# Conditioned normalised attention with output projection and residual, then a GRU

A Trainium2 kernel in raw Bass, and a series of changes to it. Each change is traced through the code, then its result is given.

The first part loops over `NP` head groups: the tensor engine puts scores in banks 0 to 3, the vector and scalar engines take `maxima` and `exps`, and the tensor engine transposes `P`, multiplies by `V` and applies the output projection through banks 4 to 7. The second part is a recurrence over `T` steps, handled in pairs; pair `pr` keeps its gate sums in columns 256:512 of banks `2 * (pr % 2)` and `2 * (pr % 2) + 1`, named `gb`. The scalar engine's `seed` copies the biases `Bc` there, then `x_group` adds input products and the step's matmuls add recurrent products with `start=False`. The scalar engine computes the gates by `ACT.Tanh`, the vector engine forms the new `h` and turns it for the next step, and GpSimd adds the residual into `outG`. All order between engines comes from explicit semaphores such as `s_sd`, `s_sum`, `s_w`, `s_h` and `s_hc`.

## The inputs

The reference program's inputs, by name, type and shape:

~~~text
x: float32 [16, 256, 512]
cond_2048: float32 [16, 512]
L0_cond_W_emb: float32 [512, 1024]
L0_cond_b_emb: float32 [1024]
L0_cond_g_norm: float32 [512]
L0_cond_W_qkv: float32 [512, 1536]
L0_cond_g_q: float32 [32]
L0_cond_g_k: float32 [32]
L0_cond_W_out: float32 [512, 512]
L1_cond_W_ih: float32 [512, 1536]
L1_cond_W_hh: float32 [512, 1536]
L1_cond_b_ih: float32 [1536]
L1_cond_b_hh: float32 [1536]
~~~

## The kernel

This version passes the check below. Parts that the changes do not touch are left out, as marked.

~~~python
from contextlib import ExitStack
import concourse.bass as bass
from concourse import mybir
F32 = mybir.dt.float32
F32R = mybir.dt.float32r
BF16 = mybir.dt.bfloat16
ALU = mybir.AluOpType
ACT = mybir.ActivationFunctionType
AXX = mybir.AxisListType.X
NB = 16
T = 256
D = 512
NH = 16
DH = 32
KC = 4
ST = 8
NT = T // ST
NU = NB * 8
NP = NU // 2
EPS = 1e-6
ADDR = 16512
SPACE = 212832
PASS = [("project", 0, 1, 0), ("rows", 1, 0)]
# ... lines 24 to 38 left out
BANK = {p: 6 if p[0] in ("project", "out") else 7 for p in PASS}
EMPTIED = {}
# ... lines 41 to 44 left out
NPR = T // 2
XG = [(q, c) for q in range(2) for c in range(KC)]
def nth(b, i, g):
    return 4 * b + 2 * (1 - g) + i
def normed(k):
    return k + 1 if k < 2 else k
def cond_resid_kernel(nc, x, cond, W_emb, b_emb, g_norm, W_qkv, g_q, g_k, W_out, W_ih, W_hh, b_ih, b_hh, out):
    xscr = nc.dram_tensor("xscr", [T, NB, D], F32, kind="Internal").ap()
    kscr = nc.dram_tensor("kscr", [T, D], F32, kind="Internal").ap()
    qscr = nc.dram_tensor("qscr", [T // 2, D], F32, kind="Internal").ap()
    xblk = nc.dram_tensor("xblk", [T, NB, D], F32, kind="Internal").ap()
    with ExitStack() as ctx:
        arena = ctx.enter_context(nc.sbuf_tensor("arena", [128, SPACE // 4], F32))
        base = [ADDR]
        def sb(name, shape, dt=F32):
            n = 2 if dt == BF16 else 4
            for k in shape[1:]:
                n *= k
            h = nc.alloc_sbuf_tensor_at(name, shape, dt, offset=base[0])
            base[0] += (n + 31) // 32 * 32
            assert base[0] <= ADDR + SPACE, name
            return h[:]
# ... lines 67 to 86 left out
        rTs = sb("rTs", [128, 2, 256])
        Bc = sb("Bc", [128, 4, 128])
        Bt = sb("Bt", [128, 2, 128])
        hG = sb("hG", [128, 2, 128])
# ... lines 91 to 97 left out
        P = sb("P", [128, 4, 4, T])
# ... lines 99 to 125 left out
        V = sb("V", [128, 2, 2, D])
# ... lines 127 to 129 left out
        PT = sb("PT", [128, 2, 4, 2, 128])
# ... lines 131 to 140 left out
        E = sb("E", [128, NB])
# ... lines 142 to 144 left out
        base[0] = a_w
        whh = sb("whh", [128, KC, 3 * D])
        x1g = [sb(f"x1g{e}", [128, ST // 2, 128]) for e in range(2)]
        x1n0 = sb("x1n0", [128, D])
        assert base[0] <= a_wi
        base[0] = a_qk
        x1T = sb("x1T", [128, 2, 4, KC, 32])
        assert base[0] <= a_xb
        base[0] = a_V
        outG = sb("outG", [128, 2, ST, 128])
        assert base[0] <= a_sq
        base[0] = a_P
        v_rz, v_v, v_w, v_n, v_c, v_h = (sb(f"v{k}", [128, 2, 128 if k == 0 else 64]) for k in range(6))
        base[0] = a_sq
        x1n1 = sb("x1n1", [128, D])
        x1n = [x1n0, x1n1]
        assert base[0] <= a_P
        ps = ctx.enter_context(nc.psum_tensor("ps", [128, 8, 512], F32))
        pS = [ps[:, 0:4, T * e:T * e + T] for e in range(2)]
        pP = ps[:, 4:6, :].rearrange("p a (j k t) -> p (a j) k t", j=2, k=2)
        pO, pR = ps[:, 5, 0:256], ps[:, 7, 0:256]
        pM = ps[:, 7, :]
        pss = ps[:, 6, 0:2 * KC * NB].rearrange("p (m b) -> p m b", b=NB)
        whg = whh.rearrange("p c (g n) -> p c g n", g=3)
        gb = [[ps[:, 2 * e + q, 256:512] for q in range(2)] for e in range(2)]
        wig = wih.rearrange("p c (g n) -> p c g n", g=3)
        def sem(name):
            return ctx.enter_context(nc.semaphore(name))
        s_x, s_lcd, s_lc, s_lwo, s_bl = (sem(n) for n in ("x", "cond", "consts", "wout", "biases"))
        s_xr = [sem("xres0"), sem("xres1")]
        s_lwe = [sem(f"wemb{c}") for c in range(KC)]
        s_lw = {g: sem(f"wqkv{g}") for g in range(3)}
        s_id, s_cT, s_cTs, s_vn, s_vT, s_cp, s_cd, s_ca, s_ss, s_aff, s_ws, s_wsd, s_woh, s_wi, s_bias = (
            sem(n) for n in ("ident", "cond_turned", "cond_kept", "consts_turned", "consts_kept", "cond_proj", "cond_low", "cond_high", "ss", "aff", "wq_high",
                             "wq_low", "wo_high", "wo_low", "bias_sum"))
        s_ssx, s_rx, s_xs, s_xT, s_xn, s_xh, s_xlo, s_xl0 = (
            sem(n) for n in ("x_squares", "x_rsqrt", "x_scaled", "x_turned", "x_affine", "x_high", "x_low", "x_low_first"))
        s_qkv, s_sq, s_red, s_rq, s_nrm, s_qT, s_v = (
            sem(n) for n in ("projected", "squared", "reduced", "rsqrt", "normed", "turned", "v_kept"))
        s_S, s_mx, s_ex, s_ri, s_rb, s_P, s_pa, s_pd, s_rT, s_pv, s_o, s_oh, s_ol, s_op = (
            sem(n) for n in ("scores", "maxima", "exps", "recips", "recips_wide", "p_turned", "p_low", "p_high", "recips_turned",
                             "pv", "o", "o_high", "o_low", "out_proj"))
        s_ev = {k: sem(f"bank{k}_empty") for k in (6, 7)}
        s_gs, s_xsq, s_ssp, s_sums, s_xs2, s_xt, s_xa = (
            sem(n) for n in ("ones_by_32", "x_block_squares", "x_block_sums", "x_sums", "x_block_scaled", "x_blocks_turned", "x_block_affine"))
        s_qk0 = [sem("q_kept0"), sem("k_kept0")]
        s_xh0, s_r11, s_raw0, s_mx0 = (sem(n) for n in ("first_x_high", "second_rows", "q_raw0", "maxima_unscaled"))
        s_xo = [sem("x1_out0"), sem("x1_out1")]
        s_xb = [sem("x1_blocks_out0"), sem("x1_blocks_out1")]
        s_hz, s_b0, s_lwh, s_lwi = (sem(n) for n in ("h_cleared", "h0_load", "whh", "wih"))
        s_1T, s_1k, s_1c, s_xd, s_sd = (
            sem(n) for n in ("first_x1_turned", "first_x1_kept", "x1_blocks_turned", "x1_tile_used", "seeded"))
        s_xl, s_xg, s_out = ([sem(f"{n}{e}") for e in range(2)] for n in ("x1_load", "x1_rows_load", "h_out"))
        s_ks, s_kl, s_kt, s_qs, s_ql, s_qt, s_q1 = (
            sem(n) for n in ("k_out", "k_blocks_in", "k_blocks_turned", "q_out", "q_blocks_in", "q_blocks_turned", "q_scaled"))
        s_x1 = sem("second_x")
        s_wl = sem("wo_low_parts")
        s_last = sem("last_og")
        s_xf = sem("first_x1_load")
        s_sum = [sem("sum0"), sem("sum1")]
        s_tr, s_u, s_w, s_n, s_d, s_h, s_hc, s_hs, s_og = (
            sem(n) for n in ("rz", "rn", "pre_n", "n", "parts_h", "h", "h_turned", "h_shifted", "og"))
        def emptied(eng, piece):
            eng.wait_ge(s_ev[BANK[piece]], EMPTIED[piece])
        def window(t):
            return hTO[:, :, 16:48] if t % 2 == 0 else hTE[:, :, 0:32]
        def turned(t):
            return hTE[:, :, 16:48] if t % 2 == 0 else hTO[:, :, 0:32]
        block = ctx.enter_context(nc.Block())
        @block.sync
        def _(sp):
            xb_v = xblk.rearrange("(t s) b d -> t (s b) d", s=ST)
            x_j = xscr.rearrange("(t r s) b (j f) -> t j (s b) r f", r=ST // 2, s=2, j=4)
            def load_x(b):
# ... lines 219 to 230 left out
            def store_k(n, i):
                sp.wait_ge(s_nrm, normed(nth(n, i, 1)))
                sp.dma_start(kscr[128 * i:128 * i + 128, :], kx[:, i, :]).then_inc(s_ks, 16)
            def load_k(n):
                sp.wait_ge(s_ks, 32 * n)
                for j in range(4):
                    sp.dma_start(kx[32 * j:32 * j + 32].rearrange("p i (u f) -> p (i u) f", u=4),
                                 kscr[:, 128 * j:128 * j + 128].rearrange("(u t) f -> t u f", t=32)).then_inc(s_kl, 16)
            def store_q(n):
                sp.wait_ge(s_nrm, normed(nth(n, 1, 0)))
                sp.dma_start(qscr, raw[:, 1, :]).then_inc(s_qs, 16)
            def load_q(n):
                sp.wait_ge(s_qs, 16 * n)
                for j in range(4):
                    sp.dma_start(raw[32 * j:32 * j + 32, 1, :].rearrange("p (u f) -> p u f", u=4),
                                 qscr[:, 128 * j:128 * j + 128].rearrange("(u t) f -> t u f", t=32)).then_inc(s_ql, 16)
            def load_residual(b, i):
                if b:
                    emptied(sp, ("out", b - 1, i))
                sp.dma_start(xres[i], x[b, 128 * i:128 * i + 128, :]).then_inc(s_xr[i], 16)
            def store_x1(b, i):
                emptied(sp, ("out", b, i))
                sp.dma_start(xscr[128 * i:128 * i + 128, b, :], x1s[i]).then_inc(s_xo[i], 16)
            def load_whh(j, k):
                g = (k + 2) % 3
                sp.dma_start(whh[32 * j:32 * j + 32, :, k * D:k * D + D],
                             W_hh[128 * j:128 * j + 128, g * D:g * D + D].rearrange("(c f) n -> f c n", c=KC)).then_inc(s_lwh, 16)
            def store_blocks(b, i):
                emptied(sp, ("out", b, i))
                for a in range(4):
                    sp.dma_start(xblk[128 * i:128 * i + 128, b, 128 * a:128 * a + 128].rearrange("t (c k) -> t c k", c=KC),
                                 x1s[i].rearrange("p (c a k) -> p a c k", c=KC, a=4)[:, a]).then_inc(s_xb[i], 16)
            def load_x1():
                sp.wait_ge(s_xo[0], 16 * (NB - 1))
                for k in range(ST):
                    sp.dma_start(x1n0[NB * k:NB * k + NB - 1, :], xscr[k, 0:NB - 1, :]).then_inc(s_xf, 16)
# ... lines 267 to 275 left out
            def load_gx(tt, j):
                sp.dma_start(x1g[tt % 2][32 * j:32 * j + 32], x_j[tt, j]).then_inc(s_xg[tt % 2], 16)
            def load_w(g):
                sp.dma_start(wstage[:, :, g * D:(g + 1) * D],
                             W_qkv[:, g * D:(g + 1) * D].rearrange("(c p) n -> p c n", p=128)).then_inc(s_lw[g], 16)
# ... lines 281 to 356 left out
            def rows(tt, j, k):
                return outG[32 * j + 16 * k:32 * j + 16 * k + 16, tt % 2].rearrange("p (r s) f -> p s r f", s=2)[:, k]
            def store_h(tt, j):
                sp.wait_ge(s_og, ST * (tt + 1))
                for k in range(2):
                    sp.dma_start(o_v[tt, j, k], rows(tt, j, k)).then_inc(s_out[tt % 2], 16)
            def store_most(j):
                for k in range(2):
                    n = ST // 2 - k
                    sp.dma_start(o_v[NT - 1, j, k, :, 0:n, :], rows(NT - 1, j, k)[:, 0:n, :]).then_inc(s_out[(NT - 1) % 2], 16)
            for t in range(T):
                tt, s = t // ST, t % ST
                if t:
                    sp.wait_ge(s_og, t)
                if tt and s < 4:
                    store_h(tt - 1, s)
# ... lines 373 to 391 left out
        def _(pe):
            def bank_free(piece):
                if EMPTIED[piece] > 1:
                    pe.wait_ge(s_ev[BANK[piece]], EMPTIED[piece] - 1)
                else:
                    pe.wait_ge(s_aff, 2)
# ... lines 398 to 421 left out
            def first_product(i, g, bank, *parts):
                for part in parts:
                    for c in range(KC):
                        first_term(i, g, bank, part, c)
# ... lines 426 to 441 left out
            def warm(n, bank=2):
                for _ in range(n):
                    pe.transpose(ps[:, bank, 0:128], ident, ident)
# ... lines 445 to 454 left out
            def scores(p):
# ... lines 456 to 469 left out
                for e in range(2):
                    for j in range(4):
                        q = slice(32 * j, 32 * j + 32)
                        last = pe.matmul(pS[e][:, j, :], qT[b % 2][q, i, c + e, :], kT[b % 2][q, :, c + e, :],
                                         start=True, stop=True)
                last.then_inc(s_S, 1)
            def turn_p(U):
                p, e = U // 2, U % 2
# ... lines 478 to 481 left out
                for j in range(4):
# ... lines 483 to 488 left out
                    for k in range(2):
                        last = pe.transpose(pP[:, j, k, :], P[:, U % 4, j, 128 * k:128 * k + 128], ident)
                    if j % 2:
                        last.then_inc(s_P, 1)
            def times_v(p):
                b, c = p // 4, 2 * (p % 2)
                pe.wait_ge(s_pa, 2 * p + 2)
                pe.wait_ge(s_pd, 2 * p + 2)
                if p % 4 == 0 and b:
                    emptied(pe, ("project", b, 0, 2))
                    emptied(pe, ("project", b, 1, 2))
                for e in range(2):
                    for k in range(2):
                        for j in range(4):
                            h = 4 * (c + e) + j
                            last = pe.matmul(pO[32 * j:32 * j + 32, 128 * e:128 * e + 128], V[:, b % 2, k, 32 * h:32 * h + 32],
                                             PT[:, e, j, k, :], start=(k == 0), stop=(k == 1))
                last.then_inc(s_pv, 1)
            def turn_recips(p):
                bank_free(("recips", p))
                pe.wait_ge(s_rb, p + 1)
                for e in range(2):
                    last = pe.transpose(pR[:, 128 * e:128 * e + 128], rB[:, e, :], ident)
                last.then_inc(s_rT, 1)
            def out_proj(b, i, between=None):
# ... lines 514 to 519 left out
                    if c == KC - 1 and between:
                        between()
                    for k, (op, wp) in enumerate(((oh, wo_h), (ol, wo_h), (oh, wo_l))):
                        last = pe.matmul(ps[:, bank, :], op[:, c, m], wp[:, c, :], start=(c == 0 and k == 0),
                                         stop=(c == KC - 1 and k == 2))
                last.then_inc(s_op, 1)
            def turn_first_x1(bank):
                v = bank.rearrange("p (c t) -> p c t", c=KC)
                pe.wait_ge(s_xf, 16 * (ST + 1))
                for c in range(KC):
                    last = pe.transpose(v[:, c, :], x1n[0][:, 128 * c:128 * c + 128], ident)
                last.then_inc(s_1T, 1)
            def x_group(pr, q, c):
                tt, r = pr // 4, pr % 4
                if (q, c) == (0, 0):
                    pe.wait_ge(s_sd, pr + 1)
                    if pr == 0:
                        pe.wait_ge(s_1k, 1)
                        pe.wait_ge(s_lwi, 48)
                    elif r == 0:
                        pe.wait_ge(s_1c, tt)
                for j in range(4):
                    last = pe.matmul(gb[pr % 2][q][32 * j:32 * j + 32, 64:256], x1T[:, tt % 2, r, c, :],
                                     wig[:, c, :, 128 * j + 64 * q:128 * j + 64 * q + 64],
                                     start=False, stop=False, skip_group_check=True)
                if r == 3 and (q, c) == (1, KC - 1):
                    last.then_inc(s_xd, 1)
            pe.wait_ge(s_id, 2)
            warm(14)
            pe.wait_ge(s_lcd, 16)
            for c in range(KC):
                last = pe.transpose(pM[:, NB * c:NB * c + NB], cnat[:, 128 * c:128 * c + 128], ident[0:NB, 0:NB])
            last.then_inc(s_cT, 1)
            warm(18)
            pe.wait_ge(s_cTs, 1)
            x_transpose(0, 0, 0)
            x_transpose(0, 1, 1)
            for c in range(KC):
                pe.wait_ge(s_lwe[c], 16)
                for h in range(2):
                    last = pe.matmul(ps[32 * c:32 * c + 32, 4 + h, :], condT[:, c, :], wemb[:, c, D * h:D * h + D],
                                     start=True, stop=True)
                    if c == KC - 1:
                        last.then_inc(s_cp, 1)
            warm(6)
            pe.wait_ge(s_lc, 64)
            pe.transpose(pM[:, 128:142], vnat, ident[0:14, 0:14]).then_inc(s_vn, 1)
            pe.wait_ge(s_cTs, 3)
            for m in range(2 * KC):
                if m % KC == 0:
                    pe.wait_ge((s_cd, s_ca)[m // KC], 1)
                last = pe.matmul(pss[:, m, :], V[:, 1, m // KC, 128 * (m % KC):128 * (m % KC) + 128], E, start=True, stop=True)
            last.then_inc(s_ss, 1)
            warm(14)
# ... lines 574 to 588 left out
            def sums(m, bank):
                if m == 2:
                    pe.wait_ge(s_gs, 4)
                pe.wait_ge(s_ssp, m - 1)
                pe.matmul(ps[:, bank, 0:8], Gs, ssp, start=True, stop=True).then_inc(s_sums, 1)
            def passed(piece, between=None):
                kind, *a = piece
                bank_free(piece)
                if kind == "project":
                    project(*a, BANK[piece], between and (lambda: passed(between)))
                elif kind == "turn":
                    turn(*a, BANK[piece])
                elif kind == "rows":
                    x_transpose(*a, BANK[piece])
                elif kind == "sums":
                    sums(*a, BANK[piece])
                else:
                    out_proj(*a, between and (lambda: passed(between)))
# ... lines 607 to 612 left out
            for p in range(NP):
                if p + 1 < NP:
                    scores(p + 1)
                turn_p(2 * p)
                turn_recips(p)
                for e, (piece, within, behind) in enumerate(slots(p)):
                    if e:
                        turn_p(2 * p + 1)
                    if piece:
                        passed(piece, within)
                    elif within:
                        passed(within)
                    if behind:
                        passed(behind)
                if p == NP - 1:
                    turn_first_x1(ps[:, 6, :])
                times_v(p)
            emptied(pe, ("out", NB - 1, 0))
            emptied(pe, ("recips", NP - 1))
            for q, c in XG:
                x_group(0, q, c)
            passed(("out", NB - 1, 1))
            for t in range(T):
                h, e = window(t), t // 2 % 2
                for q, c in ((0, 0), (0, 1), (1, 0), (0, 2), (0, 3), (1, 1), (1, 2), (1, 3)):
                    if (q, c) == (0, 0):
                        pe.wait_ge(s_hc, 2 * t if t else 1)
                        if t == 0:
                            pe.wait_ge(s_lwh, 192)
                    elif (q, c) == (0, 2) and t:
                        pe.wait_ge(s_hc, 2 * t + 1)
                    for j in range(4):
                        last = pe.matmul(gb[e][q][32 * j:32 * j + 32, 0:192], h[:, c, :],
                                         whg[:, c, :, 128 * j + 64 * q:128 * j + 64 * q + 64],
                                         start=False, stop=(c == KC - 1), skip_group_check=True)
                    if c == KC - 1:
                        last.then_inc(s_sum[q], 1)
                if t // 2 + 1 < NPR:
                    for q, c in XG[KC * (t % 2):KC * (t % 2) + KC]:
                        x_group(t // 2 + 1, q, c)
        @block.vector
        def _(v):
            def x_scale(b):
                v.wait_ge(s_rx, 2 * b + 2)
                rows = V[:, 0] if b == 1 else xb
                for i in range(2):
                    v.tensor_scalar(rows[:, i, :], rows[:, i, :], rx[:, i:i + 1], None, ALU.mult).then_inc(s_xs, 1)
            def first_affine(half, bank):
                r = ps[:, bank, :].rearrange("p (c t) -> p c t", c=2)
                v.wait_ge(s_xT, half + 1)
# ... lines 663 to 668 left out
            def x_sums(m):
                v.wait_ge(s_xsq, m - 1)
                v.tensor_reduce(ssp, sqx, AXX, ALU.add).then_inc(s_ssp, 1)
            def x_mean(m):
                v.wait_ge(s_sums, m - 1)
                if m > 2:
                    v.wait_ge(s_rx, m + 2)
                v.tensor_scalar(msp, ps[:, BANK["sums", m], 0:8], 1.0 / D, EPS, ALU.mult, ALU.add).then_inc(s_ev[BANK["sums", m]], 1)
            def turn_x(m):
                v.wait_ge(s_xs2, m - 1)
                v.wait_ge(s_kt, m - 1)
                v.transpose(xt, xq).then_inc(s_xt, 1)
# ... lines 681 to 689 left out
            def squares(b, i, g):
                k = nth(b, i, g)
                v.wait_ge(s_sq, k + 1)
                if k >= 2:
                    v.wait_ge(s_rq, 2 * (k - 1))
                v.tensor_reduce(ssq[:, i, :], sq[:, i, :].rearrange("p (h d) -> p h d", d=DH), AXX, ALU.add).then_inc(s_red, 1)
            def normalize(b, i, g):
                k = nth(b, i, g)
                rv = (kx if b and g else raw)[:, i, :].rearrange("p (h d) -> p h d", d=DH)
                src = rv if k > 2 else ps[:, 2 + k, :].rearrange("p (h d) -> p h d", d=DH)
                v.wait_ge(s_rq, 2 * k + 2)
                v.tensor_tensor(rv, src, rq[:, i, :].unsqueeze(2).to_broadcast([128, NH, DH]), ALU.mult).then_inc(s_nrm, 1)
            def keep_turned_k(i):
                v.wait_ge(s_qT, 2 * i + 1)
                v.tensor_copy(kT[0][:, 4 * i:4 * i + 4, :, :].rearrange("p u c t -> p c u t"),
                              ps[:, i, :].rearrange("p (c u t) -> p c u t", c=KC, u=4)).then_inc(s_qk0[1], 1)
            def turn_k(n):
                v.wait_ge(s_kl, 64 * n)
                v.transpose(kT[n % 2].rearrange("p u c t -> p (u c t)"), xt).then_inc(s_kt, 1)
            def turn_q(n):
                v.wait_ge(s_ql, 64 * n)
                if n + 1 < NB:
                    v.wait_ge(s_xa, 2 * n)
                else:
                    v.wait_ge(s_kt, n)
                v.transpose(kx[:, 1, :], raw[:, 1, :]).then_inc(s_qt, 1)
# ... lines 716 to 722 left out
            def wq_low(g, c):
                n = slice(g * D, (g + 1) * D)
                v.wait_ge(s_ws, 2 * (1, 0, 2)[g] + c // 2 + 1)
                v.tensor_tensor(wql[:, c, n], wstage[:, c, n], wqh[:, c, n].bitcast(F32), ALU.subtract).then_inc(s_wsd, 1)
            def keep_first_v(i):
                v.wait_ge(s_xT, 4)
                v.wait_ge(s_qkv, 5 + i)
                v.tensor_copy(V[:, 0, i, :], ps[:, 5 - i, :]).then_inc(s_v, 1)
            def maxima(p, h):
                j = slice(2 * h, 2 * h + 2)
                v.wait_ge(s_S, p + 1)
                done = v.tensor_reduce(nmx[:, p % 2, j, :], ps[:, j, :].rearrange("p j (e t) -> p j e t", e=2), AXX, ALU.max,
                                       negate=True)
# ... lines 736 to 744 left out
            def keep_turned_p(U):
                v.wait_ge(s_P, 2 * U + 2)
                v.tensor_copy(PT[:, U % 2, 2:4, :, :], pP[:, 2:4, :, :]).then_inc(s_pd, 1)
            def scale(p):
                emptied(v, ("recips", p))
                v.wait_ge(s_pv, p + 1)
                v.tensor_tensor(rTs[:, p % 2, :], pO, rTs[:, p % 2, :], ALU.mult).then_inc(s_o, 1)
# ... lines 752 to 758 left out
            def low(p):
                i, c = p % 4 // 2, 2 * (p % 2)
                q = slice(128 * i, 128 * i + 128)
                v.wait_ge(s_oh, p + 1)
                v.tensor_tensor(ol[:, c:c + 2, q], rTs[:, p % 2, :].rearrange("p (c t) -> p c t", c=2),
                                oh[:, c:c + 2, q].bitcast(F32), ALU.subtract).then_inc(s_ol, 1)
            def wo_low(c):
                v.wait_ge(s_woh, c // 2 + 1)
                v.tensor_tensor(wo_l[:, c, :], wout[:, c, :], wo_h[:, c, :].bitcast(F32), ALU.subtract).then_inc(s_wl, 1)
# ... lines 768 to 774 left out
            def turn_blocks(tt):
                v.wait_ge(s_xl[tt % 2], 64 * ((tt + 1) // 2))
                if tt >= 2:
                    v.wait_ge(s_xd, tt - 1)
                v.transpose(x1T[:, tt % 2].rearrange("p r c t -> p (r c t)"), x1n[tt % 2]).then_inc(s_1c, 1)
            v.wait_ge(s_cT, 1)
            v.wait_ge(s_id, 3)
            v.tensor_copy(condT[:, :, 0:NB], pM[:, 0:KC * NB].rearrange("p (c b) -> p c b", c=KC)).then_inc(s_cTs, 1)
            v.tensor_tensor(E2, ident[:, 0:64].rearrange("p (a b) -> p a b", b=32)[:, :, 0:NB],
                            ident[:, 64:128].rearrange("p (a b) -> p a b", b=32)[:, :, 0:NB], ALU.add).then_inc(s_cTs, 1)
            v.wait_ge(s_cTs, 2)
            v.tensor_tensor(E, E2[:, 0, :], E2[:, 1, :], ALU.add).then_inc(s_cTs, 1)
# ... lines 787 to 839 left out
            for p in range(NP):
# ... lines 841 to 844 left out
                if w == 1 and n < NB:
                    squares(n, 1, 1)
                if p + 1 < NP:
                    maxima(p + 1, 0)
                keep_turned_p(2 * p)
# ... lines 850 to 856 left out
                if n == NB and w < 3:
                    high(p - 1)
                    low(p - 1)
                if p + 1 < NP:
                    maxima(p + 1, 1)
                if w == 1 and n < NB:
# ... lines 863 to 872 left out
                keep_turned_p(2 * p + 1)
                if p in (1, NP - 1):
                    high(p - 1)
                    low(p - 1)
# ... lines 877 to 889 left out
                if w == 3 and m < NB:
                    affine(m, 1)
                if p == NP - 2:
                    out_sum(b, 0)
                if p + 1 < NP:
                    recips(p + 1)
                if b == 0 and w in (1, 2):
# ... lines 897 to 902 left out
                if w == 2 and m < NB:
                    affine(m, 0)
            scale(NP - 1)
            high(NP - 1)
            low(NP - 1)
            v.wait_ge(s_b0, 64)
            v.transpose(turned(1), hG[:, 1, :].rearrange("p (c k) -> p c k", c=KC)).then_inc(s_hc, 1)
            v.wait_ge(s_hc, 1)
            v.wait_ge(s_hz, 3)
            v.transpose(hs, window(0)).then_inc(s_hs, 1)
            out_sum(NB - 1, 1)
            for t in range(T):
                e = t // 2 % 2
                h_old, h_new = hs.rearrange("p c k -> p (c k)"), hG[:, t % 2, :]
                f = [slice(0, 64), slice(64, 128)]
                def r_times_n(q):
                    v.wait_ge(s_tr, 2 * t + q + 1)
                    v.scalar_tensor_tensor(out=v_v[:, q, :], in0=v_rz[:, q, 0:64], scalar=1.0, in1=gb[e][q][:, 0:64],
                                           op0=ALU.add, op1=ALU.mult).then_inc(s_u, 1)
                def before_n(q):
                    v.wait_ge(s_u, 2 * t + q + 1)
                    v.scalar_tensor_tensor(out=v_w[:, q, :], in0=v_v[:, q, :], scalar=0.5, in1=gb[e][q][:, 192:256],
                                           op0=ALU.mult, op1=ALU.add).then_inc(s_w, 1)
                def z_times_h(q):
                    v.wait_ge(s_hs, t + 1)
                    v.scalar_tensor_tensor(out=v_h[:, q, :], in0=v_rz[:, q, 64:128], scalar=1.0, in1=h_old[:, f[q]],
                                           op0=ALU.add, op1=ALU.mult)
                def new_part(q):
                    v.wait_ge(s_n, 2 * t + q + 1)
                    v.tensor_tensor(v_n[:, q, :], v_n[:, q, :], v_c[:, q, :], ALU.mult).then_inc(s_d, 1)
                def new_h(q):
                    v.wait_ge(s_d, 2 * t + q + 1)
                    v.scalar_tensor_tensor(out=h_new[:, f[q]], in0=v_h[:, q, :], scalar=0.5, in1=v_n[:, q, :],
                                           op0=ALU.mult, op1=ALU.add).then_inc(s_h, 1)
                def turn_h(q):
                    if t < T - 1:
                        v.wait_ge(s_h, 2 * t + q + 1)
                        v.transpose(turned(t)[:, 2 * q:2 * q + 2, :],
                                    h_new[:, f[q]].rearrange("p (c k) -> p c k", c=2)).then_inc(s_hc, 1)
                def shift_h():
                    if t < T - 1:
                        v.wait_ge(s_hc, 2 * t + 3)
                        v.transpose(hs, window(t + 1)).then_inc(s_hs, 1)
                r_times_n(0)
                before_n(0)
                if t >= 2:
                    v.wait_ge(s_og, t - 1)
                z_times_h(0)
                new_part(0)
                r_times_n(1)
                new_h(0)
                before_n(1)
                turn_h(0)
                z_times_h(1)
                new_part(1)
                new_h(1)
                turn_h(1)
                shift_h()
                if t % ST == 3 and t // ST + 1 < NT:
                    turn_blocks(t // ST + 1)
            v.wait_ge(s_h, 2 * T)
            v.tensor_tensor(outG[:, (NT - 1) % 2, ST - 1, :], hG[:, (T - 1) % 2, :], x1g[(NT - 1) % 2][:, ST // 2 - 1, :],
                            ALU.add).then_inc(s_last, 1)
        @block.scalar
        def _(s):
            def square(b, i):
                if b == 1:
# ... lines 970 to 984 left out
            def x_high(b, half):
# ... lines 986 to 991 left out
                else:
                    emptied(s, ("rows", 1, 0))
                s.copy(xh[b % 2][:, h, :], xf1 if b < 2 and half else xf).then_inc(s_xh, 1)
            def first_x_high(c):
                s.wait_ge(s_xn, c + 1)
                s.copy(xh[0][:, c, :], (xf, xf1)[c // 2][:, c % 2, :]).then_inc(s_xh0, 1)
            def second_affine(half, bank):
                r = ps[:, bank, :].rearrange("p (c t) -> p c t", c=2)
# ... lines 1000 to 1003 left out
                for k in range(2):
                    c = 2 * half + k
                    done = s.activation((xf, xf1)[half][:, k, :], r[:, k, :], ACT.Identity, bias=Shf[:, c, 1:2], scale=Aff[:, c, 1:2])
                done.then_inc(s_r11 if half else s_ev[bank], 1)
            def keep_raw(b, i, g):
# ... lines 1009 to 1011 left out
                if b and g:
                    if b > 1 and i == 0:
                        s.wait_ge(s_xa, 2 * (b - 1))
                    elif b > 1:
                        s.wait_ge(s_q1, b - 1)
                    s.copy(kx[:, i, :].rearrange("p (j c d) -> p c j d", j=4, c=KC),
                           ps[:, bank, :].rearrange("p (c j d) -> p c j d", c=KC, j=4)).then_inc(s_ev[bank], 1)
                elif b and i:
                    if b == 1:
                        s.wait_ge(s_qT, 4)
                    else:
                        s.wait_ge(s_qt, b - 1)
                    s.copy(raw[:, 1, :].rearrange("p (j c d) -> p c j d", j=4, c=KC),
                           ps[:, bank, :].rearrange("p (c j d) -> p c j d", c=KC, j=4)).then_inc(s_ev[bank], 1)
                else:
                    s.wait_ge(s_qT, b + 3)
                    s.copy(raw[:, i, :], ps[:, bank, :]).then_inc(s_ev[bank], 1)
            def square_raw(b, i, g):
                k = nth(b, i, g)
                emptied(s, ("project", b, i, g))
                s.wait_ge(s_red, k - 1)
                s.activation(sq[:, i, :], (kx if b and g else raw)[:, i, :], ACT.Square).then_inc(s_sq, 1)
            def keep_turned_q(b, i):
                bank = BANK["turn", b, i, 0]
                s.wait_ge(s_qT, b + 4)
                if b >= 2:
                    s.wait_ge(s_S, 4 * (b - 1))
                s.activation(qT[b % 2][:, i, :, :], ps[:, bank, :].rearrange("p (c t) -> p c t", c=KC), ACT.Copy,
                             scale=gqs).then_inc(s_ev[bank], 1)
            def scale_q(n):
                s.wait_ge(s_qt, n)
                s.activation(qT[n % 2][:, 1, :, :].rearrange("p c (u t) -> p c u t", u=4),
                             kx[:, 1, :].rearrange("p (u c t) -> p c u t", u=4, c=KC), ACT.Copy, scale=gqs).then_inc(s_q1, 1)
            def keep_v(b, i):
                bank = BANK["project", b, i, 2]
                s.wait_ge(s_qkv, 6 * b + 5 + i)
                if b >= 2 and i == 0:
                    s.wait_ge(s_pv, 4 * (b - 1))
                s.copy(V[:, b % 2, i, :], ps[:, bank, :]).then_inc(s_ev[bank], 1)
            def exps(p, h):
                s.wait_ge(s_mx, 2 * p + h + 1)
# ... lines 1053 to 1058 left out
            def keep_recips(p):
                s.wait_ge(s_rT, p + 1)
                if p >= 2:
                    s.wait_ge(s_ol, p - 1)
                s.copy(rTs[:, p % 2, :], pR).then_inc(s_ev[7], 1)
            def keep_turned_p(U):
                s.wait_ge(s_P, 2 * U + 1)
                if U >= 2:
                    s.wait_ge(s_pv, U // 2)
                s.copy(PT[:, U % 2, 0:2, :, :], pP[:, 0:2, :, :]).then_inc(s_pa, 1)
            def keep_first_x1(bank):
                s.wait_ge(s_1T, 1)
                s.copy(x1T[:, 0].rearrange("p r c t -> p c r t"), bank.rearrange("p (c r t) -> p c r t", c=KC, r=4)).then_inc(s_1k, 1)
            def wq_high(g, *halves):
                n = slice(g * D, (g + 1) * D)
                s.wait_ge(s_lw[g], 16)
                for k in halves:
                    c = slice(2 * k, 2 * k + 2)
                    s.copy(wqh[:, c, n], wstage[:, c, n]).then_inc(s_ws, 1)
            def square_first(k):
                s.wait_ge(s_qkv, k + 1)
                if k == 2:
                    s.wait_ge(s_red, 1)
                s.activation(sq[:, k % 2, :], ps[:, 2 + k, :], ACT.Square).then_inc(s_sq, 1)
# ... lines 1083 to 1089 left out
            s.wait_ge(s_cp, 2)
            s.copy(V[:, 1, 1, :], ps[:, 5, :]).then_inc(s_ca, 1)
            wq_high(1, 0, 1)
            for c in range(KC):
# ... lines 1094 to 1105 left out
            s.wait_ge(s_qT, 1)
            s.copy(raw[:, 0, :], ps[:, 4, :]).then_inc(s_raw0, 1)
            wq_high(2, 0, 1)
            s.wait_ge(s_qT, 2)
            s.activation(qT[0][:, 0, :, :], ps[:, 0, :].rearrange("p (c t) -> p c t", c=KC), ACT.Copy,
                         scale=gqs).then_inc(s_qk0[0], 1)
            exps(0, 0)
            keep_raw(0, 1, 0)
            exps(0, 1)
            square_raw(0, 1, 0)
            for p in range(NP):
                b, w = p // 4, p % 4
                n, m = b + 1, b + 2
                if w == 3 and m < NB:
                    x_high(m, 0)
                if w == 0 and m < NB:
                    square_blocks(m)
                if p == NP - 1:
                    emptied(s, ("out", NB - 1, 0))
                    s.dma_start(x1n0[NB - 1:128:NB, :], x1s[0][0:ST, :]).then_inc(s_xf, 16)
                keep_turned_p(2 * p)
                keep_recips(p)
                if p + 1 < NP:
                    exps(p + 1, 0)
                if n < NB:
# ... lines 1131 to 1144 left out
                keep_turned_p(2 * p + 1)
                if p + 1 < NP:
                    exps(p + 1, 1)
                if w == 0 and b:
# ... lines 1149 to 1153 left out
                        keep_raw(n, 1, 1)
                        square_raw(n, 1, 1)
                    elif w == 2:
                        keep_v(n, 0)
                if m < NB:
                    if w == 3:
                        x_high(m, 1)
                if p < 2:
                    if p == 0:
                        s.wait_ge(s_wi, KC)
                    s.copy(wo_h[:, 2 * p:2 * p + 2, :], wout[:, 2 * p:2 * p + 2, :]).then_inc(s_woh, 1)
            keep_first_x1(ps[:, 6, :])
            def seed(pr):
                e = pr % 2
                s.copy(ps[:, 2 * e:2 * e + 2, 256:512].rearrange("p q (g f) -> p q g f", g=4),
                       Bc.rearrange("p g (q f) -> p q g f", q=2)).then_inc(s_sd, 1)
            s.wait_ge(s_bias, 1)
            s.wait_ge(s_S, NP)
            seed(0)
            seed(1)
            for t in range(T):
                e = t // 2 % 2
                def gates(q):
                    s.wait_ge(s_sum[q], t + 1)
                    s.activation(v_rz[:, q, :], gb[e][q][:, 64:192], ACT.Tanh, scale=0.5).then_inc(s_tr, 1)
                def one_less_z(q):
                    s.wait_ge(s_tr, 2 * t + q + 1)
                    s.activation(v_c[:, q, :], v_rz[:, q, 64:128], ACT.Copy, bias=0.5, scale=-0.5)
                def tanh_n(q):
                    s.wait_ge(s_w, 2 * t + q + 1)
                    s.activation(v_n[:, q, :], v_w[:, q, :], ACT.Tanh).then_inc(s_n, 1)
                gates(0)
                one_less_z(0)
                tanh_n(0)
                gates(1)
                one_less_z(1)
                tanh_n(1)
                if t % 2 and t // 2 + 2 < NPR:
                    seed(t // 2 + 2)
            o_v = out.rearrange("b (t r s) (j f) -> t j s b r f", r=ST // 2, s=2, j=4)
            s.wait_ge(s_last, 1)
            for j in range(2, 4):
                s.dma_start(o_v[NT - 1, j, 1, :, ST // 2 - 1, :],
                            outG[32 * j + 16:32 * j + 32, (NT - 1) % 2, ST - 1, :]).then_inc(s_out[(NT - 1) % 2], 16)
        @block.gpsimd
        def _(g_):
            def rsqrt_x(b):
                g_.wait_ge(s_ssx, 2 * b + 2)
                g_.tensor_scalar(msx, ssx, 1.0 / D, EPS, ALU.mult, ALU.add).then_inc(s_rx, 1)
                g_.wait_ge(s_rx, 2 * b + 1)
                if b:
# ... lines 1205 to 1221 left out
            def rsqrt(b, i, g):
# ... lines 1223 to 1228 left out
                g_.tensor_tensor(rq0 if k == 2 else rq[:, i, :], msq[:, i, :], mh, ALU.pow).then_inc(s_rq, 1)
            g_.memset(ident, 0.0).then_inc(s_id, 1)
            g_.wait_ge(s_id, 1)
            g_.affine_select(out=ident, in_=ident, compare_op=ALU.not_equal, fill=1.0, base=0, pattern=[[-1, 128]],
                             channel_multiplier=1).then_inc(s_id, 1)
            g_.memset(condT, 0.0).then_inc(s_id, 1)
            g_.memset(mh, -0.5).then_inc(s_id, 1)
            rsqrt_x(0)
            g_.tensor_tensor(Gt, ident[:, 0:32], ident[:, 32:64], ALU.add).then_inc(s_gs, 1)
            g_.wait_ge(s_gs, 1)
            g_.tensor_tensor(Gt, Gt, ident[:, 64:96], ALU.add).then_inc(s_gs, 1)
            g_.wait_ge(s_gs, 2)
            g_.tensor_tensor(Gt, Gt, ident[:, 96:128], ALU.add).then_inc(s_gs, 1)
            g_.wait_ge(s_gs, 3)
            g_.tensor_copy(Gs.rearrange("p (a k) -> p a k", a=4), Gt.unsqueeze(1).to_broadcast([128, 4, 32])).then_inc(s_gs, 1)
# ... lines 1244 to 1250 left out
            for c in range(KC):
                w = wout[:, c, 128 * c:128 * c + 128]
                g_.tensor_tensor(w, w, ident, ALU.add).then_inc(s_wi, 1)
            rsqrt(0, 1, 0)
            g_.memset(hG, 0.0).then_inc(s_hz, 1)
# ... lines 1256 to 1268 left out
            g_.wait_ge(s_bl, 192)
            g_.tensor_tensor(Bc[:, 1:3, :], Bc[:, 1:3, :], Bt, ALU.add).then_inc(s_bias, 1)
            for t in range(T - 1):
                tt, k = t // ST, t % ST
                g_.wait_ge(s_h, 2 * t + 2)
                if k == 0:
                    g_.wait_ge(s_xg[tt % 2], 64 * (tt // 2 + 1))
                    if tt >= 2:
                        g_.wait_ge(s_out[tt % 2], 128 * (tt // 2))
                g_.tensor_tensor(outG[:, tt % 2, k, :], hG[:, t % 2, :], x1g[tt % 2][:, k // 2, :],
                                 ALU.add).then_inc(s_og, 1)
_INS = ['x', 'cond_2048', 'L0_cond_W_emb', 'L0_cond_b_emb', 'L0_cond_g_norm', 'L0_cond_W_qkv', 'L0_cond_g_q',
        'L0_cond_g_k', 'L0_cond_W_out', 'L1_cond_W_ih', 'L1_cond_W_hh', 'L1_cond_b_ih', 'L1_cond_b_hh']
_OUTS = [((16, 256, 512), 'float32')]
def kernel(**inputs):
# ... lines 1284 to 1289 left out
    for name in _INS:
        a = _np.ascontiguousarray(inputs[name])
        arrays[f"in_{name}_dram"] = a
        args.append(nc.dram_tensor(f"in_{name}_dram", a.shape, _mybir.dt.from_np(a.dtype), kind="ExternalInput").ap())
    for i, (shape, dtype) in enumerate(_OUTS):
        dt = _mybir.dt.from_np(_np.dtype(dtype))
        args.append(nc.dram_tensor(f"out_{i}_dram", shape, dt, kind="ExternalOutput").ap())
# ... lines 1297 to 1301 left out
~~~

## The check

Each version is built for the chip and then run in the instruction-level simulator with its race detector on. The run must end, and the outputs must be finite and agree with the reference within bounds. A version can fail by a data race (a PSUM bank conflict among them), a semaphore race, a deadlock, NaN or inf, wrong values, a read of memory that it has not written, or a refusal by the build. The simulator fills memory that was never written with NaN and refuses most reads of bytes that still belong to an earlier tile.

## Change 1, to the kernel above

~~~diff
--- before.py
+++ after.py
@@ -642,7 +642,7 @@
                     elif (q, c) == (0, 2) and t:
                         pe.wait_ge(s_hc, 2 * t + 1)
                     for j in range(4):
-                        last = pe.matmul(gb[e][q][32 * j:32 * j + 32, 0:192], h[:, c, :],
+                        last = pe.matmul(ps[32 * j:32 * j + 32, 2 * e + q, 0:192], h[:, c, :],
                                          whg[:, c, :, 128 * j + 64 * q:128 * j + 64 * q + 64],
                                          start=False, stop=(c == KC - 1), skip_group_check=True)
                     if c == KC - 1:
~~~

The change makes the recurrent matmuls write columns 0:192 of bank `2 * e + q` directly instead of the first 192 columns of `gb[e][q]`. Two things are to be checked: whether the recurrent products land on the columns that `seed` and `x_group` fill and that `gates` and `r_times_n` read, and whether the written-bits there make `start=False` give the intended sums.

`seed` copies `Bc` into columns 256:512 of banks `2 * e` and `2 * e + 1`. Through `gb`, `x_group` adds there, `gates` reads 64:192 of it, `r_times_n` reads 0:64 and `before_n` reads 192:256. The recurrent products now go to bank columns 0:192, and no line of the step loop reads those.

The last `scores` call writes each of banks 0 to 3 twice with `start=True`, for `e` = 0 and then `e` = 1. The second write clears the bank's bits and sets those of 256:512, leaving 0:256 clear. In 0:192 the first recurrent matmul overwrites and later ones add. In 256:512 the bits stay set, so `x_group` adds onto the seeds as intended. The banks and semaphore counts are unaltered, so no wait is lost.

What fails is the sum itself. `gates` applies `ACT.Tanh` to bias plus input product, and `r_times_n` multiplies by a bias alone. The product of `h` with `whg` reaches neither in any step, so the run ends with wrong values.

Verdict: it gives wrong values.

Result: the version gave wrong values.

~~~text
output 0 (16, 256, 512): relative error 9.959e-02 (under 2e-2 is asked for); farthest at (1, 0, 505): -3.545637369155884 for -1.4209399223327637
~~~

## Change 2, to the kernel above

~~~diff
--- before.py
+++ after.py
@@ -529,17 +529,22 @@
                 for c in range(KC):
                     last = pe.transpose(v[:, c, :], x1n[0][:, 128 * c:128 * c + 128], ident)
                 last.then_inc(s_1T, 1)
+            def first_seed():
+                pe.wait_ge(s_bias, 1)
+                for k in range(4):
+                    pe.matmul(ps[:, k, 0:256], ident, Bc[:, :, 64 * (k % 2):64 * (k % 2) + 64], start=True, stop=False, skip_group_check=True)
             def x_group(pr, q, c):
                 tt, r = pr // 4, pr % 4
                 if (q, c) == (0, 0):
-                    pe.wait_ge(s_sd, pr + 1)
+                    if pr >= 2:
+                        pe.wait_ge(s_sd, pr - 1)
                     if pr == 0:
                         pe.wait_ge(s_1k, 1)
                         pe.wait_ge(s_lwi, 48)
                     elif r == 0:
                         pe.wait_ge(s_1c, tt)
                 for j in range(4):
-                    last = pe.matmul(gb[pr % 2][q][32 * j:32 * j + 32, 64:256], x1T[:, tt % 2, r, c, :],
+                    last = pe.matmul(ps[32 * j:32 * j + 32, 2 * (pr % 2) + q, 64:256], x1T[:, tt % 2, r, c, :],
                                      wig[:, c, :, 128 * j + 64 * q:128 * j + 64 * q + 64],
                                      start=False, stop=False, skip_group_check=True)
                 if r == 3 and (q, c) == (1, KC - 1):
@@ -625,6 +630,7 @@
                     if behind:
                         passed(behind)
                 if p == NP - 1:
+                    first_seed()
                     turn_first_x1(ps[:, 6, :])
                 times_v(p)
             emptied(pe, ("out", NB - 1, 0))
@@ -642,7 +648,7 @@
                     elif (q, c) == (0, 2) and t:
                         pe.wait_ge(s_hc, 2 * t + 1)
                     for j in range(4):
-                        last = pe.matmul(gb[e][q][32 * j:32 * j + 32, 0:192], h[:, c, :],
+                        last = pe.matmul(ps[32 * j:32 * j + 32, 2 * e + q, 0:192], h[:, c, :],
                                          whg[:, c, :, 128 * j + 64 * q:128 * j + 64 * q + 64],
                                          start=False, stop=(c == KC - 1), skip_group_check=True)
                     if c == KC - 1:
@@ -917,11 +923,11 @@
                 f = [slice(0, 64), slice(64, 128)]
                 def r_times_n(q):
                     v.wait_ge(s_tr, 2 * t + q + 1)
-                    v.scalar_tensor_tensor(out=v_v[:, q, :], in0=v_rz[:, q, 0:64], scalar=1.0, in1=gb[e][q][:, 0:64],
+                    v.scalar_tensor_tensor(out=v_v[:, q, :], in0=v_rz[:, q, 0:64], scalar=1.0, in1=ps[:, 2 * e + q, 0:64],
                                            op0=ALU.add, op1=ALU.mult).then_inc(s_u, 1)
                 def before_n(q):
                     v.wait_ge(s_u, 2 * t + q + 1)
-                    v.scalar_tensor_tensor(out=v_w[:, q, :], in0=v_v[:, q, :], scalar=0.5, in1=gb[e][q][:, 192:256],
+                    v.scalar_tensor_tensor(out=v_w[:, q, :], in0=v_v[:, q, :], scalar=0.5, in1=ps[:, 2 * e + q, 192:256],
                                            op0=ALU.mult, op1=ALU.add).then_inc(s_w, 1)
                 def z_times_h(q):
                     v.wait_ge(s_hs, t + 1)
@@ -1163,25 +1169,20 @@
                         s.wait_ge(s_wi, KC)
                     s.copy(wo_h[:, 2 * p:2 * p + 2, :], wout[:, 2 * p:2 * p + 2, :]).then_inc(s_woh, 1)
             keep_first_x1(ps[:, 6, :])
-            def seed(pr):
-                e = pr % 2
-                s.copy(ps[:, 2 * e:2 * e + 2, 256:512].rearrange("p q (g f) -> p q g f", g=4),
-                       Bc.rearrange("p g (q f) -> p q g f", q=2)).then_inc(s_sd, 1)
-            s.wait_ge(s_bias, 1)
-            s.wait_ge(s_S, NP)
-            seed(0)
-            seed(1)
             for t in range(T):
                 e = t // 2 % 2
                 def gates(q):
                     s.wait_ge(s_sum[q], t + 1)
-                    s.activation(v_rz[:, q, :], gb[e][q][:, 64:192], ACT.Tanh, scale=0.5).then_inc(s_tr, 1)
+                    s.activation(v_rz[:, q, :], ps[:, 2 * e + q, 64:192], ACT.Tanh, scale=0.5).then_inc(s_tr, 1)
                 def one_less_z(q):
                     s.wait_ge(s_tr, 2 * t + q + 1)
                     s.activation(v_c[:, q, :], v_rz[:, q, 64:128], ACT.Copy, bias=0.5, scale=-0.5)
                 def tanh_n(q):
                     s.wait_ge(s_w, 2 * t + q + 1)
                     s.activation(v_n[:, q, :], v_w[:, q, :], ACT.Tanh).then_inc(s_n, 1)
+                def seed():
+                    s.copy(ps[:, 2 * e:2 * e + 2, 0:256].rearrange("p q (g f) -> p q g f", g=4),
+                           Bc.rearrange("p g (q f) -> p q g f", q=2)).then_inc(s_sd, 1)
                 gates(0)
                 one_less_z(0)
                 tanh_n(0)
@@ -1189,7 +1190,7 @@
                 one_less_z(1)
                 tanh_n(1)
                 if t % 2 and t // 2 + 2 < NPR:
-                    seed(t // 2 + 2)
+                    seed()
             o_v = out.rearrange("b (t r s) (j f) -> t j s b r f", r=ST // 2, s=2, j=4)
             s.wait_ge(s_last, 1)
             for j in range(2, 4):
~~~

The change moves the gate sums to columns 0:256 of banks 0 to 3 and seeds the first two pairs by `first_seed` matmuls on the tensor engine. Two things are to be checked: whether `first_seed` writes only after `maxima` and `exps` have finished reading the last scores, and whether the written-bits it leaves make later `start=False` matmuls add onto both its sums and those `seed` copies in.

At p = NP - 1 the call `first_seed()` follows `turn_p(2 * p)` and `turn_p(2 * p + 1)` in the tensor engine's program. Their transposes read all four `j` of `P` for both `e`, the exponentials of the last scores. The kernel above passes the race detector with these reads, so they follow the `exps` that fill `P`, and `exps` waits for `maxima` through `s_mx`. Matmuls start and complete in program order, so the seeds land after the last score is read.

Each seed matmul covers 128 partitions with `start=True`. By the Trainium skill's page "PSUM — Partial Sum Buffer" it clears the bank's bits and sets those of columns 0:256. Every later matmul there has `start=False` and stays within 0:256, and scalar copies leave bits alone, so sums add onto both kinds of seed.

`seed()` first runs at t = 1, after `tanh_n(1)` has awaited both `before_n`; it raises `s_sd` to 1, the `pr - 1` of pair 2. Its read of `Bc` follows `s_sum`, raised after the tensor engine's `s_bias` wait.

Verdict: it passes the check.

Result: the version passed the check.

## Change 3, on top of change 2

~~~diff
--- before.py
+++ after.py
@@ -154,7 +154,7 @@
         outG = sb("outG", [128, 2, ST, 128])
         assert base[0] <= a_sq
         base[0] = a_P
-        v_rz, v_v, v_w, v_n, v_c, v_h = (sb(f"v{k}", [128, 2, 128 if k == 0 else 64]) for k in range(6))
+        v_r, v_z, v_v, v_w, v_n, v_c, v_h = (sb(f"v{k}", [128, 2, 64]) for k in range(7))
         base[0] = a_sq
         x1n1 = sb("x1n1", [128, D])
         x1n = [x1n0, x1n1]
@@ -166,7 +166,6 @@
         pM = ps[:, 7, :]
         pss = ps[:, 6, 0:2 * KC * NB].rearrange("p (m b) -> p m b", b=NB)
         whg = whh.rearrange("p c (g n) -> p c g n", g=3)
-        gb = [[ps[:, 2 * e + q, 256:512] for q in range(2)] for e in range(2)]
         wig = wih.rearrange("p c (g n) -> p c g n", g=3)
         def sem(name):
             return ctx.enter_context(nc.semaphore(name))
@@ -201,9 +200,9 @@
         s_wl = sem("wo_low_parts")
         s_last = sem("last_og")
         s_xf = sem("first_x1_load")
-        s_sum = [sem("sum0"), sem("sum1")]
-        s_tr, s_u, s_w, s_n, s_d, s_h, s_hc, s_hs, s_og = (
-            sem(n) for n in ("rz", "rn", "pre_n", "n", "parts_h", "h", "h_turned", "h_shifted", "og"))
+        s_sum, s_sumz = [sem("sum0"), sem("sum1")], sem("sum_z")
+        s_tr, s_tz, s_u, s_w, s_n, s_d, s_h, s_hc, s_hs, s_og = (
+            sem(n) for n in ("r", "z", "rn", "pre_n", "n", "parts_h", "h", "h_turned", "h_shifted", "og"))
         def emptied(eng, piece):
             eng.wait_ge(s_ev[BANK[piece]], EMPTIED[piece])
         def window(t):
@@ -640,7 +639,7 @@
             passed(("out", NB - 1, 1))
             for t in range(T):
                 h, e = window(t), t // 2 % 2
-                for q, c in ((0, 0), (0, 1), (1, 0), (0, 2), (0, 3), (1, 1), (1, 2), (1, 3)):
+                for q, c in ((0, 0), (0, 1), (1, 0), (1, 1), (0, 2), (0, 3), (1, 2), (1, 3)):
                     if (q, c) == (0, 0):
                         pe.wait_ge(s_hc, 2 * t if t else 1)
                         if t == 0:
@@ -648,11 +647,17 @@
                     elif (q, c) == (0, 2) and t:
                         pe.wait_ge(s_hc, 2 * t + 1)
                     for j in range(4):
-                        last = pe.matmul(ps[32 * j:32 * j + 32, 2 * e + q, 0:192], h[:, c, :],
-                                         whg[:, c, :, 128 * j + 64 * q:128 * j + 64 * q + 64],
+                        last = pe.matmul(ps[32 * j:32 * j + 32, 2 * e + q, 0:128], h[:, c, :],
+                                         whg[:, c, 0:2, 128 * j + 64 * q:128 * j + 64 * q + 64],
                                          start=False, stop=(c == KC - 1), skip_group_check=True)
                     if c == KC - 1:
                         last.then_inc(s_sum[q], 1)
+                for q, c in XG:
+                    for j in range(4):
+                        last = pe.matmul(ps[32 * j:32 * j + 32, 2 * e + q, 128:192], h[:, c, :],
+                                         whg[:, c, 2, 128 * j + 64 * q:128 * j + 64 * q + 64],
+                                         start=False, stop=(c == KC - 1), skip_group_check=True)
+                last.then_inc(s_sumz, 1)
                 if t // 2 + 1 < NPR:
                     for q, c in XG[KC * (t % 2):KC * (t % 2) + KC]:
                         x_group(t // 2 + 1, q, c)
@@ -923,7 +928,7 @@
                 f = [slice(0, 64), slice(64, 128)]
                 def r_times_n(q):
                     v.wait_ge(s_tr, 2 * t + q + 1)
-                    v.scalar_tensor_tensor(out=v_v[:, q, :], in0=v_rz[:, q, 0:64], scalar=1.0, in1=ps[:, 2 * e + q, 0:64],
+                    v.scalar_tensor_tensor(out=v_v[:, q, :], in0=v_r[:, q, :], scalar=1.0, in1=ps[:, 2 * e + q, 0:64],
                                            op0=ALU.add, op1=ALU.mult).then_inc(s_u, 1)
                 def before_n(q):
                     v.wait_ge(s_u, 2 * t + q + 1)
@@ -931,7 +936,8 @@
                                            op0=ALU.mult, op1=ALU.add).then_inc(s_w, 1)
                 def z_times_h(q):
                     v.wait_ge(s_hs, t + 1)
-                    v.scalar_tensor_tensor(out=v_h[:, q, :], in0=v_rz[:, q, 64:128], scalar=1.0, in1=h_old[:, f[q]],
+                    v.wait_ge(s_tz, t + 1)
+                    v.scalar_tensor_tensor(out=v_h[:, q, :], in0=v_z[:, q, :], scalar=1.0, in1=h_old[:, f[q]],
                                            op0=ALU.add, op1=ALU.mult)
                 def new_part(q):
                     v.wait_ge(s_n, 2 * t + q + 1)
@@ -951,15 +957,15 @@
                         v.transpose(hs, window(t + 1)).then_inc(s_hs, 1)
                 r_times_n(0)
                 before_n(0)
+                r_times_n(1)
+                before_n(1)
                 if t >= 2:
                     v.wait_ge(s_og, t - 1)
                 z_times_h(0)
+                z_times_h(1)
                 new_part(0)
-                r_times_n(1)
                 new_h(0)
-                before_n(1)
                 turn_h(0)
-                z_times_h(1)
                 new_part(1)
                 new_h(1)
                 turn_h(1)
@@ -1171,23 +1177,26 @@
             keep_first_x1(ps[:, 6, :])
             for t in range(T):
                 e = t // 2 % 2
-                def gates(q):
+                def gate_r(q):
                     s.wait_ge(s_sum[q], t + 1)
-                    s.activation(v_rz[:, q, :], ps[:, 2 * e + q, 64:192], ACT.Tanh, scale=0.5).then_inc(s_tr, 1)
-                def one_less_z(q):
-                    s.wait_ge(s_tr, 2 * t + q + 1)
-                    s.activation(v_c[:, q, :], v_rz[:, q, 64:128], ACT.Copy, bias=0.5, scale=-0.5)
+                    s.activation(v_r[:, q, :], ps[:, 2 * e + q, 64:128], ACT.Tanh, scale=0.5).then_inc(s_tr, 1)
+                def gate_z():
+                    s.wait_ge(s_sumz, t + 1)
+                    s.activation(v_z, ps[:, 2 * e:2 * e + 2, 128:192], ACT.Tanh, scale=0.5).then_inc(s_tz, 1)
+                def one_less_z():
+                    s.wait_ge(s_tz, t + 1)
+                    s.activation(v_c, v_z, ACT.Copy, bias=0.5, scale=-0.5)
                 def tanh_n(q):
                     s.wait_ge(s_w, 2 * t + q + 1)
                     s.activation(v_n[:, q, :], v_w[:, q, :], ACT.Tanh).then_inc(s_n, 1)
                 def seed():
                     s.copy(ps[:, 2 * e:2 * e + 2, 0:256].rearrange("p q (g f) -> p q g f", g=4),
                            Bc.rearrange("p g (q f) -> p q g f", q=2)).then_inc(s_sd, 1)
-                gates(0)
-                one_less_z(0)
+                gate_r(0)
+                gate_r(1)
+                gate_z()
+                one_less_z()
                 tanh_n(0)
-                gates(1)
-                one_less_z(1)
                 tanh_n(1)
                 if t % 2 and t // 2 + 2 < NPR:
                     seed()
~~~

The change splits the r and z gates, giving z its own matmuls, semaphores `s_sumz` and `s_tz` and buffer `v_z`, and reorders the vector and scalar work. Two things are to be checked: whether the z matmuls stay apart from `gate_r`, `r_times_n` and `before_n` reading the same `ps` banks, and whether `v_z` and `v_c` are rewritten only after the previous step has read them.

`gate_r(0)` waits for `s_sum[0]`, raised by the last matmul of (q, c) = (0, 3). Behind that matmul come (1, 2) and (1, 3) in bank `2 * e + 1`, then the new loop over `XG`, whose first 16 matmuls write columns 128:192 of bank `2 * e`. No wait stands before them. `gate_r(0)` reads columns 64:128 of that bank, and `r_times_n(0)` and `before_n(0)` read it too, held only by `s_tr` and `s_u`.

The columns differ but the bank is one. The Trainium skill's page "PSUM — Partial Sum Buffer" forbids two engines on one bank and quadrant at once, reads included. At t = 0 the z matmuls in bank 0 and the scalar read of bank 0 are unordered, which is a race here and a collision on the chip.

The buffers hold. `new_part` reads `v_c` and raises `s_d`; `new_h`, `s_h` and `turn_h` bring `s_hc` to 2t + 3, with `z_times_h` ahead in the vector FIFO. The next z matmuls await that count, and `gate_z` and `one_less_z` follow them through `s_sumz` and `s_tz`.

Verdict: it fails with a data race.

Result: the version failed with a data race.

~~~text
PsumBankConflict: PSUM bank conflict (core 0): Activation READ(ps) and the earlier PE WRITE(ps) both use PSUM bank 0, partitions 0-31, and nothing orders them: the earlier instruction is PE instruction #4480 and engine Activation is only synchronized with PE instructions through #4467. Two engines may not access one 2048-byte PSUM bank within the same 32-partition quadrant at the same time, reads included and whether or not their bytes overlap (here partitions 0-31 on PE and 0-127 on Activation): the bank is one single-ported RAM per partition and the hardware does not arbitrate. On trn2 the NEFF runs to completion and NRT reports TRAINIUM_NC_ERROR_TYPE_PSUM_COLLISION (NRT_EXEC_COMPLETED_WITH_ERR, code 1004), a colliding read can return corrupted data and a colliding Activation or DVE write is mostly dropped; measured for every pairing of a PE write, an Activation read or write and a DVE read or write in one block, clean across quadrants and across banks. Order the two with a semaphore wait, or put them on different banks. (neuron-cc's scheduler fences such pairs, in a pass concourse does not run; Tile serializes the accesses to each PSUM bank.)
[cut]
~~~
